# A change to a kernel

A Trainium2 kernel in raw Bass. Each change is traced through the code before it is run; then its result is given, and at the end why.

## The inputs

From the reference program:

~~~python
kernel_name = 'mk_conv_attn_hybrid_d2_conv_nchw512_r2_e1adaa'
~~~

The reference program's inputs, by name, type and shape:

~~~text
x: float32 [4, 256, 32, 32]
L0_conv_wk: float32 [128, 256]
L0_conv_bk: float32 [128]
L0_conv_wv: float32 [128, 256]
L0_conv_bv: float32 [128]
L0_conv_wq: float32 [128, 256]
L0_conv_bq: float32 [128]
L0_conv_wwg: float32 [128, 128]
L0_conv_bn1_g: float32 [128]
L0_conv_bn1_b: float32 [128]
L0_conv_bn1_m: float32 [128]
L0_conv_bn1_v: float32 [128]
L0_conv_wout: float32 [256, 128]
L0_conv_bout: float32 [256]
L0_conv_bn2_g: float32 [256]
L0_conv_bn2_b: float32 [256]
L0_conv_bn2_m: float32 [256]
L0_conv_bn2_v: float32 [256]
L1_attn_w_qkv: float32 [256, 768]
L1_attn_w_out: float32 [256, 256]
L1_attn_b_out: float32 [256]
L1_ffn_Wr: float32 [256, 8]
L1_ffn_W1: float32 [8, 256, 1024]
L1_ffn_b1: float32 [8, 1024]
L1_ffn_W2: float32 [8, 1024, 256]
L1_ffn_b2: float32 [8, 256]
~~~

## The kernel

This version passes the check below. Parts that the changes do not touch are left out, as marked.

~~~python
from contextlib import ExitStack
import concourse.bass as bass
from concourse import mybir
F32 = mybir.dt.float32
F16 = mybir.dt.float16
I32 = mybir.dt.int32
ALU = mybir.AluOpType
ACT = mybir.ActivationFunctionType
X_AXIS = mybir.AxisListType.X
P = 128
B, C, N = 4, 256, 1024
CC = C // P
NT = N // P
HALF = 512
IC = 128
HEADS, D = 8, 32
GH = 4
GROUPS = HEADS // GH
QK_ROWS = 3 * D
E, HID = 8, 1024
HC = HID // P
TT = 256
TILES = (2 * B * N) // TT + E - 1
REGION = B * N + TT
TABLE = TILES + 1
LOADS = 26
WSCALE = 64.0
MSCALE = 64.0
WE = 8192
BIG = 3.0e38
EPS = 1e-5
LOAD_GROUP = 16 * 10
MAX_FROM, MAX_EACH = 4, 3
MAX_AT = [[n for n in range(32) if MAX_FROM + n // MAX_EACH == st] for st in range(16)]
FREE = 1
PLACES = ("tk_made st_res1 ln1_kept pv_made fT_made st_v st_res0 rT_kept_v listed "
          "hs_kept st_out0 st_out1 f_kept qhi_kept qlo_kept vt_kept_a vt_kept_v idx_kept "
          "nrm_kept y_kept f_out st_q0 st_q1 y_made st_y0 st_y1 "
          "")
def hybrid_block(nc, x, wk, bk, wv, bv, wq, bq, wwg, bn1_g, bn1_b, bn1_m, bn1_v, wout, bout,
                 bn2_g, bn2_b, bn2_m, bn2_v, w_qkv, w_out, b_out, wr, w1, b1, w2, b2, out):
    ctx = ExitStack()
    def sem(name):
        return ctx.enter_context(nc.semaphore(name))
    def scratch(name, shape, dt):
        return nc.dram_tensor(name, shape, dt, kind="Internal").ap()
    q_hi_d, q_lo_d = scratch("q_hi_d", (B * C, N), F16), scratch("q_lo_d", (B * C, N), F16)
    k_hi_d, k_lo_d = scratch("k_hi_d", (B * C, N), F16), scratch("k_lo_d", (B * C, N), F16)
    v_d = scratch("v_d", (B * N, C), F32)
    res0_d = scratch("res0_d", (B * N, C), F32)
    res1_d = scratch("res1_d", (B * N, C), F32)
    list_d = scratch("list_d", (E * REGION, 2 * C), F16)
    y_d = scratch("y_d", (TILES * TT, C), F32)
    last_d = scratch("last_d", (P, WE), F16)
    with ctx:
        def sb(name, shape, dt):
            return ctx.enter_context(nc.sbuf_tensor(name, shape, dt))
        WB = sb("WB", [P, E, WE], F16)
        WORK = sb("WORK", [P, 17664], F32)
        PP = [ctx.enter_context(nc.psum_tensor(f"PP{i}", [P, 2 * HALF], F32)) for i in range(4)]
        identf = sb("identf", [P, P], F32)
        ident16 = sb("ident16", [P, P], F16)
        below16 = sb("below16", [P, P], F16)
        ones16 = sb("ones16", [P, P], F16)
        onesf = sb("onesf", [P, D], F32)
        wr16 = sb("wr16", [P, CC, 2, E], F16)
        b1c = sb("b1c", [P, E, HC], F32)
        vec = sb("vec", [P, 32], F32)
        small = sb("small", [P, 8, 8], F32)
        bst = sb("bst", [P, NT, 6], F32)
        mv = sb("mv", [P, NT, 2], F32)
        nmax = sb("nmax", [P, NT], F32)
        rsum = sb("rsum", [P, NT], F32)
        rinv = sb("rinv", [P, NT], F32)
        mxp = sb("mxp", [P, 16, 2], F32)
        mx = sb("mx", [P, 2, 16], F32)
        nmr = sb("nmr", [16, P], F16)
        w8 = sb("w8", [P, E], F32)
        ebase = sb("ebase", [P, E], F32)
        pick1 = sb("pick1", [P, B * NT, E], F32)
        pick2 = sb("pick2", [P, B * NT, E], F32)
        rank = sb("rank", [P, B * NT, E], F32)
        gate1 = sb("gate1", [P, B * NT], F32)
        gate2 = sb("gate2", [P, B * NT], F32)
# ... lines 85 to 89 left out
        def word_view(a, n):
            return WORK[:, a:a + n]
        o = [0]
        def take(n):
            o[0] += n
            assert o[0] <= 17664
            return word_view(o[0] - n, n)
        X = take(2048).rearrange("p (c n) -> p c n", c=CC)
        QV = take(2048)
# ... lines 99 to 101 left out
        PA = take(3072)
        prob = [PA[:, i * N:(i + 1) * N] for i in range(3)]
        y1 = PA[:, 0:N]
        VT = PA[:, 0:2048].rearrange("p (t c) -> p t c", t=NT)
        tok = take(2048).rearrange("p (t c) -> p t c", t=NT)
        QS = take(2048)
# ... lines 108 to 124 left out
        QP = take(4096).bitcast(F16).rearrange("p (u f h n) -> p u f h n", u=2, f=2, h=GH)
        KP = take(4096).bitcast(F16).rearrange("p (u h n) -> p u h n", u=2, h=GH)
        VV = take(2048).rearrange("p (u j d) -> p u j d", u=2, j=NT)
        OS = take(2048).rearrange("p (g n) -> p g n", g=GROUPS)
        rin = take(512)
        t1 = take(2048).rearrange("p (t c) -> p t c", t=NT)
        rows = take(2048).bitcast(F16).rearrange("p (t s c) -> p t s c", t=NT, s=2)
        wo_sb = take(512).rearrange("p (c n) -> p c n", c=CC)
        LASTW = WB[:, E - 1, :]
        PR = LASTW.bitcast(F32).rearrange("p (u h n) -> p u h n", u=2, h=GH)
        ln32 = LASTW[:, 0:4096].bitcast(F32).rearrange("p (t c) -> p t c", t=NT)
        lnr = LASTW[:, 4096:8192].rearrange("p (t s n) -> p t s n", t=NT, s=4)
        o[0] = 0
        xs = [take(512).bitcast(F16).rearrange("p (a s c) -> p a s c", a=2, s=2) for _ in range(2)]
        xT = [take(512).bitcast(F16).rearrange("p (s n) -> p s n", s=4) for _ in range(2)]
        hid = [take(2048).rearrange("p (k n) -> p k n", k=HC) for _ in range(2)]
        hs = [take(2048).bitcast(F16).rearrange("p (s k n) -> p s k n", s=2, k=HC) for _ in range(2)]
        ysb = [take(512).rearrange("p (a c) -> p a c", a=2) for _ in range(2)]
        b2b = take(2048).rearrange("p (e c) -> p e c", e=E)
        zero = take(512).bitcast(F16).rearrange("p (a c) -> p a c", a=2)
        TB = take(2048)
        cnt, lists = TB[:, 0:8], TB[:, 8:16]
        incl, start = TB[:, 16:24], TB[:, 24:32]
        thr = TB[:, 32:48]
        seq, seqc = TB[:, 48:88], TB[:, 88:128]
        te, tk = TB[:, 128:168], TB[:, 168:208]
        one8 = TB[:, 208:216]
        cmp = TB[:, 256:256 + TABLE * E].rearrange("p (s e) -> p s e", s=TABLE)
        big = TB[:, 640:640 + 256].rearrange("p (t e) -> p t e", e=E)
        big2 = TB[:, 896:896 + 256].rearrange("p (t e) -> p t e", e=E)
        tile_e = TB[:, 1152:1152 + TABLE].bitcast(I32)
        tile_row = TB[:, 1192:1192 + TABLE].bitcast(I32)
        zrow = TB[:, 1232:1240].bitcast(I32)
        zrowf = TB[:, 1240:1248]
        slot = TB[:, 1248:1312].bitcast(I32).rearrange("p (k t) -> p k t", k=2)
        slotf = TB[:, 1312:1376].rearrange("p (k t) -> p k t", k=2)
        slot_now = TB[:, 1376:1392].bitcast(I32).rearrange("p (k t) -> p k t", k=2)
        o[0] = 0
        yg = [take(2048).rearrange("p (k t c) -> p k t c", k=2, t=4) for _ in range(2)]
        tf = [take(1024).rearrange("p (t c) -> p t c", t=4) for _ in range(2)]
        ob = [take(1024).rearrange("p (c n) -> p c n", c=CC) for _ in range(2)]
        def hidden_bank(k):
            return PP[k // 2 % 2][:, (k % 2) * HALF:(k % 2) * HALF + TT]
        def turned_bank(u):
            return PP[3][:, u * HALF:(u + 1) * HALF].bitcast(F16)
        S = {}
        def s(name):
            if name not in S:
                S[name] = sem(name)
            return S[name]
        for name in ("ld_w ld_x pool_const pe_prep dve_prep act_prep mv_prep "
                     "q_made v_made k_made q_kept v_kept k_kept sc_made max_kept exp_kept ks_kept "
                     "av_made y1_kept cv_made cv_kept x1_kept tk_made tk_kept_a tk_kept_v stat_kept "
                     "sd_kept ln_kept lnT_made lnT_kept_a lnT_kept_v qk_made qhi_kept qlo_kept vt_made "
                     "vt_kept_a vt_kept_v res0_kept st_res0 st_v st_q0 st_q1 "
                     "ld_stage0 ld_stage1 scaled split_hi split_lo st_last wts_split "
                     "ld_g0 ld_g1 ld_nm00 ld_nm01 ld_nm10 ld_nm11 st_made e_kept pv_made nrm_kept "
                     "c_made c_kept nm_kept nmT_made nmr_kept ld_wo ld_res0 pr_made t1_kept stat1_kept "
                     "sd1_kept ln1_kept hi_kept rows_kept rT_made rT_kept_a rT_kept_v lg_made pick_kept "
                     "gexp_kept rk_made idx_kept st_list st_res1 phase_b cnt_made table_kept zero_kept "
                     "ld_last ld_b2 st_zero ld_xs0 ld_xs1 xT_made xT_kept h_made h_kept hs_kept "
                     "y_made y_kept st_y0 st_y1 slot_kept idx_now ld_y0 ld_y1 ld_t0 ld_t1 f_kept "
                     "fT_made f_out st_out0 st_out1 kone_kept scatter_on gather_on listed").split():
            s(name)
        block = ctx.enter_context(nc.Block())
        BQ, BV, BK, G1, BB1, M1, V1, S1, BE1 = range(9)
        BO, G2, BB2, M2, V2, S2, BE2 = (10 + 2 * i for i in range(7))
        @block.sync
        def _(sp):
            for name in PLACES.split():
                sp.sem_inc(s(name), FREE)
            col = lambda a: a.rearrange("(p o) -> p o", o=1)
            n_w = 0
            for dst, src in ((wq_raw, wq), (wv_raw, wv), (wk_raw, wk),
                             (wo_raw, wout.rearrange("(c p) i -> p c i", p=P)), (wwg_raw, wwg),
                             (wqkv_sb, w_qkv.rearrange("(c p) n -> p c n", p=P)),
                             (wr_raw, wr.rearrange("(c p) e -> p c e", p=P)),
                             (bob, b_out.rearrange("(o c) -> o c", o=1).broadcast_to((P, C))),
                             (b1_raw, b1.rearrange("e (k p) -> (e k) p", p=P)),
                             (vec[:, BQ:BQ + 1], col(bq)), (vec[:, BV:BV + 1], col(bv)),
                             (vec[:, BK:BK + 1], col(bk)), (vec[:, G1:G1 + 1], col(bn1_g)),
                             (vec[:, BB1:BB1 + 1], col(bn1_b)), (vec[:, M1:M1 + 1], col(bn1_m)),
                             (vec[:, V1:V1 + 1], col(bn1_v)),
                             *((vec[:, at + c:at + c + 1], col(src[c * P:(c + 1) * P]))
                               for at, src in ((BO, bout), (G2, bn2_g), (BB2, bn2_b), (M2, bn2_m), (V2, bn2_v))
                               for c in range(CC))):
                sp.dma_start(dst, src).then_inc(s("ld_w"), 16)
                n_w += 1
            assert n_w == LOADS
            xv = x.rearrange("b (c p) h w -> b p c (h w)", p=P)
            qk_d = ((q_hi_d, q_lo_d), (k_hi_d, k_lo_d))
            with sp.Fori(0, B) as b:
                sp.wait_ge(s("tk_made"), FREE + b * 2)
                sp.dma_start(X, xv[bass.ds(b, 1)].rearrange("o p c n -> p (o c) n")).then_inc(s("ld_x"), 16)
                sp.wait_ge(s("res0_kept"), b + 1)
                sp.dma_start(res0_d[bass.ds(b * N, N), :].rearrange("(t p) c -> p t c", p=P), tok)\
                  .then_inc(s("st_res0"), 16)
                for u in range(4):
                    sp.wait_ge(s("qlo_kept"), FREE + b * 4 + (u + 1))
                    for k in range(2):
                        dst = qk_d[u // 2][k][bass.ds(b * C + (u % 2) * P, P), :]
                        sp.dma_start(dst, qs[:, u % 2, k, :]).then_inc(s(f"st_q{u % 2}"), 16)
                sp.wait_ge(s("vt_kept_a"), FREE + b + 1)
                sp.wait_ge(s("vt_kept_v"), FREE + b + 1)
                sp.dma_start(v_d[bass.ds(b * N, N), :].rearrange("(t p) c -> p t c", p=P), VT)\
                  .then_inc(s("st_v"), 16)
            sp.wait_ge(s("st_res0"), FREE + 16 * B)
            sp.wait_ge(s("st_q0"), FREE + 64 * B)
            sp.wait_ge(s("st_q1"), FREE + 64 * B)
            sp.wait_ge(s("st_v"), FREE + 16 * B)
            sp.wait_ge(s("vt_made"), 2 * B)
            sp.wait_ge(s("split_lo"), 32)
            sp.dma_start(wo_sb, w_out.rearrange("(c p) n -> p c n", p=P)).then_inc(s("ld_wo"), 16)
            def load_group(b, g, par):
                ld = s(f"ld_g{par}")
                row = b * C + g * P
                for r, src in enumerate((q_hi_d, q_hi_d, q_lo_d)):
                    part = src[bass.ds(row, P), :].rearrange("(h d) (f n) -> d h f n", d=D, f=2)
                    for f in range(2):
                        sp.dma_start(QP[r * D:(r + 1) * D, par, f], part[:, :, f, :]).then_inc(ld, 16)
                for r, src in enumerate((k_hi_d, k_lo_d, k_hi_d)):
                    part = src[bass.ds(row, P), :].rearrange("(h d) n -> d h n", d=D)
                    sp.dma_start(KP[r * D:(r + 1) * D, par], part).then_inc(ld, 16)
                sp.dma_start(VV[:, par], v_d[bass.ds(b * N, N), g * P:(g + 1) * P]
                             .rearrange("(j p) d -> p j d", p=P)).then_inc(ld, 16)
            def store_max(par, f, b_next):
                sp.wait_ge(s("nmr_kept"), b_next)
                sp.dma_start(QP[QK_ROWS:QK_ROWS + 1, par, f].rearrange("o h n -> o (h n)"),
                             nmr[:, :]).then_inc(s(f"ld_nm{par}{f}"), 16)
            load_group(0, 0, 0)
            store_max(0, 0, 1)
            store_max(0, 1, 2)
            with sp.Fori(0, B) as b:
                batches, first_token = sp.snap(FREE + b), sp.snap(b * N)
                sp.wait_ge(s("st_res1"), FREE + b * 16)
                sp.wait_ge(s("ln1_kept"), batches)
                sp.dma_start(t1, res0_d[bass.ds(first_token, N), :].rearrange("(t p) c -> p t c", p=P))\
                  .then_inc(s("ld_res0"), 16)
                for g in range(GROUPS):
                    sp.wait_ge(s("pv_made"), FREE + b * 32 + g * 16)
                    if g == 0:
                        load_group(b, 1, 1)
                    else:
                        load_group((b + 1) % B, 0, 0)
                    for f in range(2):
                        store_max(1 - g, f, b * 4 + (2 * g + f + 3))
                sp.wait_ge(s("t1_kept"), b + 1)
                sp.dma_start(res1_d[bass.ds(b * N, N), :].rearrange("(t p) c -> p t c", p=P), t1)\
                  .then_inc(s("st_res1"), 16)
            sp.wait_ge(s("st_res1"), FREE + 16 * B)
            sp.wait_ge(s("st_last"), 16)
            sp.wait_ge(s("phase_b"), 1)
            sp.dma_start(LASTW, last_d[:, :]).then_inc(s("ld_last"), 16)
            sp.dma_start(b2b, b2.rearrange("(o e) c -> o e c", o=1).broadcast_to((P, E, C)))\
              .then_inc(s("ld_b2"), 16)
            sp.wait_ge(s("table_kept"), 1)
            sp.wait_ge(s("zero_kept"), 1)
            for e in range(E):
                r = sp.value_load(zrow[0:1, e:e + 1], min_val=0, max_val=E * REGION - TT)
                sp.dma_start(list_d[bass.ds(r, TT), :].rearrange("(a p) c -> p a c", p=P), zero)\
                  .then_inc(s("st_zero"), 16)
            sp.wait_ge(s("st_zero"), 16 * E)
            sp.wait_ge(s("st_list"), 16 * 2 * NT * B)
            def load_rows(t, u, n_before):
                r = sp.value_load(tile_row[0:1, t], min_val=0, max_val=E * REGION - TT)
                sp.dma_start(xs[u], list_d[bass.ds(r, TT), :].rearrange("(a p) (s c) -> p a s c", p=P, s=2))\
                  .then_inc(s(f"ld_xs{u}"), 16)
            load_rows(slice(0, 1), 0, 0)
            load_rows(slice(1, 2), 1, 0)
            with sp.Fori(0, (TILES - 1) // 2) as i:
                for u in range(2):
                    sp.wait_ge(s("xT_made"), i * 2 + (u + 1))
                    if u == 0:
                        load_rows(bass.ds(i * 2 + 2, 1), u, None)
                    else:
                        load_rows(bass.ds(i * 2 + 3, 1), u, None)
                    sp.wait_ge(s("y_kept"), FREE + i * 2 + (u + 1))
                    sp.dma_start(y_d[bass.ds(i * (2 * TT) + u * TT, TT), :]
                                 .rearrange("(a p) c -> p a c", p=P), ysb[u]).then_inc(s(f"st_y{u}"), 16)
            sp.wait_ge(s("y_kept"), FREE + TILES)
            sp.dma_start(y_d[(TILES - 1) * TT:TILES * TT, :].rearrange("(a p) c -> p a c", p=P), ysb[0])\
              .then_inc(s("st_y0"), 16)
            ov = out.rearrange("b (c p) h w -> b p c (h w)", p=P)
            with sp.Fori(0, B) as b:
                for f in range(2):
                    sp.wait_ge(s("fT_made"), FREE + b * 2)
                    sp.dma_start(tf[f], res1_d[bass.ds(b * N + f * HALF, HALF), :]
                                 .rearrange("(t p) c -> p t c", p=P)).then_inc(s(f"ld_t{f}"), 16)
                for f in range(2):
                    sp.wait_ge(s("f_out"), FREE + b * 2 + (f + 1))
                    sp.dma_start(ov[bass.ds(b, 1), :, :, f * HALF:(f + 1) * HALF]
                                 .rearrange("o p c n -> p (o c) n"), ob[f]).then_inc(s(f"st_out{f}"), 16)
# ... lines 317 to 319 left out
        def _(pool):
            def one_where(m, op, base):
                pool.affine_select(out=m[:, :], in_=m[:, :], compare_op=op, fill=1.0, base=base,
                                   pattern=[[-1, P]], channel_multiplier=1)
# ... lines 324 to 334 left out
            pool.drain()
            pool.sem_inc(s("pool_const"), 1)
            parts = []
            for e in [E - 1] + list(range(E - 1)):
# ... lines 339 to 343 left out
            def load_part(i):
                dst = stage[:, i % 2, :]
                if parts[i][2] >= 2 * CC * HID:
                    dst = dst.rearrange("p (k n) -> p k n", k=4)
                pool.dma_start(dst, parts[i][1]).then_inc(s(f"ld_stage{i % 2}"), 16)
# ... lines 349 to 364 left out
            with pool.Fori(0, B) as b:
                pool.wait_ge(s("idx_kept"), FREE + b + 1)
                pool.sem_inc(s("scatter_on"), 1)
                for t in range(NT):
                    for k in range(2):
# ... lines 370 to 372 left out
                pool.wait_ge(s("st_list"), (b + 1) * (16 * 2 * NT))
                pool.sem_inc(s("listed"), 1)
            pool.wait_ge(s("phase_b"), 1)
            pool.wait_ge(s("st_res1"), FREE + 16 * B)
            pool.wait_ge(s("st_list"), 16 * 2 * NT * B)
            for k in range(B * N // TT):
# ... lines 379 to 382 left out
            pool.drain()
            pool.sem_inc(s("zero_kept"), 1)
            pool.wait_ge(s("slot_kept"), 1)
            pool.wait_ge(s("st_y0"), FREE + 16 * ((TILES + 1) // 2))
            pool.wait_ge(s("st_y1"), FREE + 16 * (TILES // 2))
            with pool.Fori(0, B) as b:
                pool.wait_ge(s("idx_now"), b + 1)
                for f in range(2):
                    pool.wait_ge(s("f_kept"), FREE + b * 2)
                    pool.sem_inc(s("gather_on"), 1)
                    for t in range(4):
                        for k in range(2):
# ... lines 395 to 399 left out
        def _(act):
# ... lines 401 to 403 left out
            with act.Fori(0, B) as b:
                act.wait_ge(s("q_made"), b + 1)
                act.activation(q_sb, PP[0][:, :], ACT.Identity, bias=vec[:, BQ:BQ + 1]).then_inc(s("q_kept"), 1)
                act.wait_ge(s("st_v"), FREE + b * 16)
                for i in range(NT):
                    act.wait_ge(s("max_kept"), b * NT + (i + 1))
                    if i >= 3:
                        act.wait_ge(s("av_made"), b * NT + (i - 2))
                    act.activation(prob[i % 3], PP[i % 3][:, :], ACT.Exp, bias=nmax[:, i:i + 1],
                                   accum_out=rsum[:, i:i + 1]).then_inc(s("exp_kept"), 1)
                for c in range(CC):
                    act.wait_ge(s("cv_kept"), b * 2 + (c + 1))
                    act.activation(X[:, c], X[:, c], ACT.Relu, bias=vec[:, BE2 + c:BE2 + c + 1])\
                       .then_inc(s("x1_kept"), 1)
                act.wait_ge(s("tk_made"), FREE + b * 2 + 1)
                act.wait_ge(s("st_res0"), FREE + b * 16)
                act.activation(tok[:, 0:4], PP[2][:, :].rearrange("p (t c) -> p t c", t=4), ACT.Copy)\
                   .then_inc(s("tk_kept_a"), 1)
                act.wait_ge(s("stat_kept"), b + 1)
                act.activation(small[:, 2], small[:, 1], ACT.Sqrt).then_inc(s("sd_kept"), 1)
                act.wait_ge(s("lnT_made"), b * 2 + 1)
                act.activation(lnT[:, 0], PP[0][:, :], ACT.Copy).then_inc(s("lnT_kept_a"), 1)
                for u in range(4):
                    act.wait_ge(s("qk_made"), b * 4 + (u + 1))
                    if u >= 2:
                        act.wait_ge(s(f"st_q{u % 2}"), FREE + b * 64 + 32)
                    act.activation(qs[:, u % 2, 0], PP[(u + 2) % 4][:, :], ACT.Copy,
                                   scale=C ** -0.5 if u < 2 else 1.0).then_inc(s("qhi_kept"), 1)
                act.wait_ge(s("vt_made"), b * 2 + 1)
                act.activation(VT[:, 0:4], PP[2][:, :].rearrange("p (t c) -> p t c", t=4), ACT.Copy)\
                   .then_inc(s("vt_kept_a"), 1)
            with act.Fori(0, B) as b:
                act.wait_ge(s("rT_kept_v"), FREE + b)
                for g in range(GROUPS):
                    for st in range(16):
                        if st < 2:
                            act.wait_ge(s("pv_made"), FREE + b * 32 + g * 16)
                        else:
                            act.wait_ge(s("pv_made"), FREE + b * 32 + (g * 16 + st - 1))
                        for pr in range(2):
                            act.wait_ge(s("st_made"), b * 64 + (g * 32 + st * 2 + pr + 1))
                            act.activation(PR[:, st % 2, 2 * pr:2 * pr + 2], PP[pr][:, :]
                                           .rearrange("p (h n) -> p h n", h=2), ACT.Exp).then_inc(s("e_kept"), 1)
                act.wait_ge(s("stat1_kept"), b + 1)
                act.activation(small[:, 2], small[:, 1], ACT.Sqrt).then_inc(s("sd1_kept"), 1)
                act.wait_ge(s("ln1_kept"), FREE + b + 1)
                act.wait_ge(s("listed"), FREE + b)
                act.activation(rows[:, :, 0, :], ln32, ACT.Copy).then_inc(s("hi_kept"), 1)
                act.wait_ge(s("rT_made"), b * 2 + 1)
                act.activation(lnr[:, 0:4], PP[2][:, :].bitcast(F16).rearrange("p (t s n) -> p t s n", t=4, s=4),
                               ACT.Copy).then_inc(s("rT_kept_a"), 1)
                act.wait_ge(s("pick_kept"), b + 1)
                act.activation(rs[:, 2], rs[:, 2], ACT.Exp, scale=1.0 / WSCALE).then_inc(s("gexp_kept"), 1)
            act.wait_ge(s("table_kept"), 1)
            def gelus(t, u, at):
                e = act.value_load(tile_e[0:1, at], min_val=0, max_val=E - 1)
                for k in range(HC):
                    act.wait_ge(s("h_made"), t * HC + (k + 1))
                    act.activation(hid[u][:, k], hidden_bank(k), ACT.Gelu,
                                   bias=b1c[:, bass.ds(e, 1), k], scale=1.0 / WSCALE)\
                       .then_inc(s("h_kept"), 1)
            gelus(0, 0, slice(0, 1))
            with act.Fori(0, (TILES - 1) // 2) as i:
                for u in (1, 0):
                    act.wait_ge(s("hs_kept"), FREE + i * 8 + (0 if u else 4))
                    gelus(i * 2 + (1 if u else 2), u, bass.ds(i * 2 + (1 if u else 2), 1))
            with act.Fori(0, B) as b:
                for f in range(2):
                    act.wait_ge(s("fT_made"), FREE + b * 2 + (f + 1))
                    act.wait_ge(s(f"st_out{f}"), FREE + b * 16)
                    act.activation(ob[f], PP[f][:, :].rearrange("p (c n) -> p c n", c=CC), ACT.Copy)\
                       .then_inc(s("f_out"), 1)
        @block.tensor
        def _(pe):
            def product(dst, pairs, sem_name=None):
                for n, (lhsT, rhs) in enumerate(pairs):
                    mm = pe.matmul(dst, lhsT, rhs, start=(n == 0), stop=(n == len(pairs) - 1))
                if sem_name:
                    mm.then_inc(s(sem_name), 1)
            pe.wait_ge(s("pool_const"), 1)
            pe.wait_ge(s("ld_w"), 16 * LOADS)
            for c in range(CC):
                cols = slice(c * P, (c + 1) * P)
                pe.transpose(PP[0][:, c * P:(c + 1) * P], wq_raw[:, cols], identf[:, :])
                pe.transpose(PP[0][:, 256 + c * P:256 + (c + 1) * P], wv_raw[:, cols], identf[:, :])
                pe.transpose(PP[0][:, 512 + c * P:512 + (c + 1) * P], wo_raw[:, c], identf[:, :])
            pe.transpose(PP[0][:, 896:896 + E * HC], b1_raw, identf[0:E * HC, 0:E * HC])
            pe.transpose(PP[0][:, 768:896], wwg_raw, identf[:, :]).then_inc(s("pe_prep"), 1)
            pe.wait_ge(s("dve_prep"), 1)
            for c in range(CC):
                product(PP[1][:, c * P:(c + 1) * P], [(wk_raw[:, c * P:(c + 1) * P], wwgT)])
            product(PP[1][:, 512:640], [(bkr, wwgT)], "pe_prep")
            pe.wait_ge(s("dve_prep"), 2)
            with pe.Fori(0, B) as b:
                def halves(dst, w, src, sem_name):
                    for h in range(2):
                        n = slice(h * HALF, (h + 1) * HALF)
                        product(dst[:, n], [(w(c), src[:, c, n]) for c in range(CC)],
                                sem_name if h else None)
# ... lines 503 to 512 left out
                def scores(i):
                    if i == 0:
                        pe.wait_ge(s("q_kept"), b + 1)
                        pe.wait_ge(s("v_kept"), b + 1)
                    elif i == 2:
                        pe.wait_ge(s("k_kept"), b + 1)
                    elif i >= 3:
                        pe.wait_ge(s("exp_kept"), b * NT + (i - 2))
                    for h in range(2):
                        product(PP[i % 3][:, h * HALF:(h + 1) * HALF],
                                [(v_sb[:, i * P:(i + 1) * P], q_sb[:, h * HALF:(h + 1) * HALF])],
                                "sc_made" if h else None)
                def weigh(i):
                    pe.wait_ge(s("exp_kept"), b * NT + (i + 1))
                    pe.wait_ge(s("ks_kept"), b * NT + (i + 1))
                    if i == 0:
                        pe.wait_ge(s("vt_kept_v"), FREE + b)
                    for h in range(2):
                        mm = pe.matmul(PP[3][:, h * HALF:(h + 1) * HALF], kTs[:, i % 3],
                                       prob[i % 3][:, h * HALF:(h + 1) * HALF],
                                       start=(i == 0), stop=(i == NT - 1))
                    mm.then_inc(s("av_made"), 1)
# ... lines 535 to 545 left out
                for t in range(NT):
# ... lines 547 to 551 left out
                    if t % 4 == 3:
                        mm.then_inc(s("tk_made"), 1)
                for c in range(CC):
                    for t in range(NT):
# ... lines 556 to 569 left out
            def max_pair(n, par, base):
                f, h, i = n // 16, n // 4 % 4, n % 4
                for k in range(2):
                    at = 2 * n + k
                    if not isinstance(base, int) or at >= 2:
                        pe.wait_ge(s("c_kept"), base + (at - 1))
                    mm = pe.matmul(PP[3][:, k * HALF:(k + 1) * HALF],
                                   QP[0:QK_ROWS, par, f, h, i * P:(i + 1) * P],
                                   KP[0:QK_ROWS, par, h, k * HALF:(k + 1) * HALF], start=True, stop=True)
                    mm.then_inc(s("c_made"), 1)
            def max_row(f, n_half):
                pe.wait_ge(s("nm_kept"), n_half)
                pe.transpose(PP[3][0:16, 0:P], mx[:, f], identf[:, :]).then_inc(s("nmT_made"), 1)
            pe.wait_ge(s("ld_g0"), LOAD_GROUP)
            for n in range(32):
                if n == 16:
                    max_row(0, 1)
                    pe.wait_ge(s("nmr_kept"), 1)
                max_pair(n, 0, 0)
            max_row(1, 2)
            with pe.Fori(0, B) as b:
                pe.wait_ge(s("idx_kept"), FREE + b)
                for g in range(GROUPS):
                    def weigh_heads(st):
                        f, j = st // 8, st % 8
                        pe.wait_ge(s("e_kept"), b * 64 + (g * 32 + st * 2 + 2))
                        if j == 0:
                            pe.wait_ge(s("nrm_kept"), FREE + b * 4 + (g * 2 + f))
                        for h in range(GH):
                            pe.matmul(PP[2][h * D:(h + 1) * D, 0:HALF], VV[:, g, j, h * D:(h + 1) * D],
                                      PR[:, st % 2, h], start=(j == 0), stop=(j == 7))
                        for h in range(GH):
                            mm = pe.matmul(PP[2][h * D:(h + 1) * D, HALF:2 * HALF], onesf[:, :],
                                           PR[:, st % 2, h], start=(j == 0), stop=(j == 7))
                        mm.then_inc(s("pv_made"), 1)
                    for st in range(16):
                        f, j = st // 8, st % 8
# ... lines 607 to 621 left out
                        for n in MAX_AT[st]:
                            if n == 0:
                                pe.wait_ge(s(f"ld_g{1 - g}"), b * LOAD_GROUP + LOAD_GROUP * (g + 1))
                            if n == 16:
                                max_row(0, b * 4 + (2 * g + 3))
                                pe.wait_ge(s("nmr_kept"), b * 4 + (2 * g + 3))
                            max_pair(n, 1 - g, b * 128 + 64 * (g + 1))
                    weigh_heads(15)
                    max_row(1, b * 4 + (2 * g + 4))
                pe.wait_ge(s("nrm_kept"), FREE + b * 4 + 4)
                pe.wait_ge(s("ld_wo"), 16)
                for t in range(NT):
                    product(PP[t // 4][:, (t % 4) * C:(t % 4 + 1) * C],
                            [(OS[:, c, t * P:(t + 1) * P], wo_sb[:, c]) for c in range(CC)],
                            "pr_made" if t % 4 == 3 else None)
                pe.wait_ge(s("rows_kept"), b + 1)
                pe.wait_ge(s("nmr_kept"), b * 4 + 6)
                for t in range(NT):
                    for q in range(4):
# ... lines 641 to 645 left out
                for t in range(NT):
                    if t == 0:
                        pe.wait_ge(s("rT_kept_a"), b + 1)
                    if t == 4:
                        pe.wait_ge(s("rT_kept_v"), FREE + b + 1)
                    product(PP[0][:, t * 2 * E:(t + 1) * 2 * E],
                            [(lnr[:, t, q], wr16[:, q % 2].rearrange("p s e -> p (s e)")) for q in range(4)],
# ... lines 653 to 661 left out
            def expert(at):
                return pe.value_load(tile_e[0:1, at], min_val=0, max_val=E - 1)
            def weights(e, off, n):
                return WB[:, bass.ds(e, 1), off:off + n].rearrange("p o n -> p (o n)")
            def turn(t, u, n_load):
                pe.wait_ge(s(f"ld_xs{u}"), n_load)
                if not (isinstance(t, int) and t < 2):
                    pe.wait_ge(s("xT_kept"), t - 1)
                for q in range(4):
                    for a in range(2):
                        at = q * TT + a * P
                        mm = pe.transpose(turned_bank(u)[:, at:at + P],
                                          xs[u][:, a, q // 2, (q % 2) * P:(q % 2 + 1) * P], ident16[:, :])
                mm.then_inc(s("xT_made"), 1)
            MEET = ((0, 0), (0, 1), (1, 0))
            def first(t, u, e):
                pe.wait_ge(s("xT_kept"), t + 1)
                for k in range(HC):
                    if not (isinstance(t, int) and k < 4):
                        pe.wait_ge(s("h_kept"), t * HC + (k - 3))
                    product(hidden_bank(k),
                            [(weights(e, (w * CC + c) * HID + k * P, P), xT[u][:, d * CC + c])
                             for w, d in MEET for c in range(CC)], "h_made")
            def second(t, u, e):
                pe.wait_ge(s("hs_kept"), FREE + t * 4 + 4)
                for a in range(2):
                    product(PP[2][:, u * HALF + a * C:u * HALF + (a + 1) * C],
                            [(hs[u][:, d, k, a * P:(a + 1) * P], weights(e, 2 * CC * HID + (w * HC + k) * C, C))
                             for w, d in MEET for k in range(HC)], "y_made" if a else None)
            turn(0, 0, 16)
            first(0, 0, expert(slice(0, 1)))
            turn(1, 1, 16)
            with pe.Fori(0, (TILES - 1) // 2) as i:
# ... lines 695 to 698 left out
                turn(i * 2 + 2, 0, i * 16 + 32)
                pe.wait_ge(s("y_kept"), FREE + i * 2)
                second(i * 2, 0, e0)
                first(i * 2 + 2, 0, e2)
                turn(i * 2 + 3, 1, i * 16 + 32)
                pe.wait_ge(s("y_kept"), FREE + i * 2)
                second(i * 2 + 1, 1, e1)
            pe.wait_ge(s("y_kept"), FREE + TILES - 2)
            second(TILES - 1, 0, expert(slice(TILES - 1, TILES)))
            with pe.Fori(0, B) as b:
                for f in range(2):
                    pe.wait_ge(s("f_kept"), FREE + b * 2 + (f + 1))
                    pe.wait_ge(s("f_out"), FREE + b * 2)
                    for c in range(CC):
                        for t in range(4):
                            mm = pe.transpose(PP[f][:, c * HALF + t * P:c * HALF + (t + 1) * P],
                                              tf[f][:, t, c * P:(c + 1) * P], identf[:, :])
                    mm.then_inc(s("fT_made"), 1)
        @block.vector
        def _(dve):
            def per_tile(a):
                return a.unsqueeze(2).broadcast_to((P, a.shape[1], E))
            def per_expert(a, n):
                return a.unsqueeze(1).broadcast_to((P, n, E))
# ... lines 723 to 751 left out
            dve.drain()
            dve.sem_inc(s("dve_prep"), 1)
            def statistics(src, out_sem):
                for t in range(NT):
                    dve.bn_stats(bst[:, t], src[:, t])
                dve.drain()
                for t in range(NT):
                    dve.bn_aggr(mv[:, t], bst[:, t])
                dve.drain()
                dve.tensor_scalar(small[:, 1], mv[:, :, 1], EPS, None, ALU.add).then_inc(s(out_sem), 1)
            with dve.Fori(0, B) as b:
# ... lines 763 to 768 left out
                def scale_keys(i):
                    dve.wait_ge(s("exp_kept"), b * NT + (i + 1))
                    dve.reciprocal(rinv[:, i:i + 1], rsum[:, i:i + 1])
                    dve.drain()
                    if i >= 3:
                        dve.wait_ge(s("av_made"), b * NT + (i - 2))
                    dve.tensor_scalar(kTs[:, i % 3], kT[:, i * P:(i + 1) * P], rinv[:, i:i + 1], None,
                                      ALU.mult).then_inc(s("ks_kept"), 1)
# ... lines 777 to 788 left out
                for c in range(CC):
                    dve.wait_ge(s("cv_made"), b * 2 + (c + 1))
                    dve.scalar_tensor_tensor(out=X[:, c], in0=PP[c][:, :], scalar=vec[:, S2 + c:S2 + c + 1],
                                             in1=X[:, c], op0=ALU.mult, op1=ALU.add).then_inc(s("cv_kept"), 1)
                dve.wait_ge(s("tk_made"), FREE + b * 2 + 2)
                dve.wait_ge(s("st_res0"), FREE + b * 16)
                dve.tensor_copy(tok[:, 4:8], PP[3][:, :].rearrange("p (t c) -> p t c", t=4))\
                   .then_inc(s("tk_kept_v"), 1)
# ... lines 797 to 801 left out
                dve.drain()
                dve.wait_ge(s("st_q0"), FREE + b * 64)
                dve.wait_ge(s("st_q1"), FREE + b * 64)
                for t in range(NT):
                    dve.tensor_scalar(ln[:, t], tok[:, t], mv[:, t, 0:1], small[:, 3, t:t + 1],
# ... lines 807 to 818 left out
                dve.tensor_copy(VT[:, 4:8], PP[3][:, :].rearrange("p (t c) -> p t c", t=4))\
                   .then_inc(s("vt_kept_v"), 1)
            for name, n in (("st_v", 16), ("st_q0", 64), ("st_q1", 64), ("st_res0", 16)):
                dve.wait_ge(s(name), FREE + n * B)
            dve.memset(KP[QK_ROWS:QK_ROWS + 1], MSCALE).then_inc(s("kone_kept"), 1)
            def reduce_pair(n, base):
                for k in range(2):
                    dve.wait_ge(s("c_made"), base + (2 * n + k + 1))
                    dve.tensor_reduce(mxp[:, n % 16, k:k + 1], PP[3][:, k * HALF:(k + 1) * HALF], X_AXIS,
                                      ALU.max).then_inc(s("c_kept"), 1)
            def join_halves(f, sem_row, n_row, n_half):
                dve.drain()
                dve.tensor_reduce(mx[:, f], mxp[:, :, :], X_AXIS, ALU.max, negate=True)
                dve.drain()
                dve.tensor_scalar(mx[:, f], mx[:, f], 1.0 / MSCALE, None, ALU.mult).then_inc(s("nm_kept"), 1)
                dve.wait_ge(s("nmT_made"), n_half)
                if sem_row:
                    dve.wait_ge(s(sem_row), n_row)
                dve.tensor_copy(nmr[:, :], PP[3][0:16, 0:P]).then_inc(s("nmr_kept"), 1)
            for n in range(32):
                reduce_pair(n, 0)
                if n == 15:
                    join_halves(0, None, 0, 1)
            join_halves(1, "ld_nm00", 16, 2)
            with dve.Fori(0, B) as b:
                for g in range(GROUPS):
                    def normalise(f):
                        dve.wait_ge(s("pv_made"), FREE + b * 32 + (g * 16 + 8 * f + 8))
                        dve.reciprocal(rin, PP[2][:, HALF:2 * HALF])
                        dve.drain()
                        dve.tensor_tensor(OS[:, g, f * HALF:(f + 1) * HALF], PP[2][:, 0:HALF], rin, ALU.mult)\
                           .then_inc(s("nrm_kept"), 1)
                    for st in range(16):
                        if st == 8:
                            normalise(0)
                        for n in MAX_AT[st]:
                            reduce_pair(n, b * 128 + 64 * (g + 1))
                            if n == 15:
                                join_halves(0, f"ld_nm{g}1", b * 16 + 16, b * 4 + (2 * g + 3))
                    normalise(1)
                    join_halves(1, f"ld_nm{1 - g}0", b * 16 + 16 * (g + 1), b * 4 + (2 * g + 4))
                dve.wait_ge(s("ld_res0"), b * 16 + 16)
                for h in range(2):
                    dve.wait_ge(s("pr_made"), b * 2 + (h + 1))
                    dve.tensor_tensor(t1[:, 4 * h:4 * h + 4], PP[h][:, :].rearrange("p (t c) -> p t c", t=4),
                                      t1[:, 4 * h:4 * h + 4], ALU.add)
                dve.drain()
                dve.sem_inc(s("t1_kept"), 1)
                statistics(t1, "stat1_kept")
                dve.wait_ge(s("sd1_kept"), b + 1)
                dve.reciprocal(small[:, 3], small[:, 2])
                dve.drain()
                for t in range(NT):
                    dve.tensor_scalar(ln32[:, t], t1[:, t], mv[:, t, 0:1], small[:, 3, t:t + 1],
                                      ALU.subtract, ALU.mult)
                dve.drain()
                dve.sem_inc(s("ln1_kept"), 1)
                dve.wait_ge(s("hi_kept"), b + 1)
                dve.tensor_tensor(rows[:, :, 1, :], ln32, rows[:, :, 0, :], ALU.subtract)\
                   .then_inc(s("rows_kept"), 1)
                dve.wait_ge(s("rT_made"), b * 2 + 2)
                dve.tensor_copy(lnr[:, 4:8], PP[3][:, :].bitcast(F16).rearrange("p (t s n) -> p t s n", t=4, s=4))\
                   .then_inc(s("rT_kept_v"), 1)
                logit, oh1, oh2, val, rest, rk, tmp = [rt[:, i] for i in range(7)]
                dve.wait_ge(s("lg_made"), b + 1)
                dve.tensor_copy(tmp, PP[0][:, 0:NT * 2 * E].rearrange("p (t s e) -> p t s e", t=NT, s=2)[:, :, 1])
                dve.drain()
                dve.tensor_tensor(logit, PP[0][:, 0:NT * 2 * E]
                                  .rearrange("p (t s e) -> p t s e", t=NT, s=2)[:, :, 0], tmp, ALU.add)
                dve.drain()
                def largest(src, top, one_hot):
                    dve.tensor_reduce(top, src, X_AXIS, ALU.max)
                    dve.drain()
                    dve.tensor_tensor(val, src, per_tile(top), ALU.is_equal)
                    dve.drain()
                    dve.tensor_tensor(val, val, per_expert(w8[:, :], NT), ALU.mult)
                    dve.drain()
                    dve.tensor_reduce(rs[:, 3], val, X_AXIS, ALU.max)
                    dve.drain()
                    dve.tensor_tensor(one_hot, per_expert(w8[:, :], NT), per_tile(rs[:, 3]), ALU.is_equal)
                    dve.drain()
                largest(logit, rs[:, 0], oh1)
                dve.scalar_tensor_tensor(out=rest, in0=oh1, scalar=-BIG, in1=logit, op0=ALU.mult, op1=ALU.add)
                dve.drain()
                largest(rest, rs[:, 1], oh2)
                dve.tensor_tensor(rs[:, 2], rs[:, 1], rs[:, 0], ALU.subtract)
                dve.tensor_tensor(pick16[:, :, :], oh1, oh2, ALU.add)
                dve.drain()
                for t in range(NT):
                    dve.tensor_tensor(cum16[:, t + 1], cum16[:, t], pick16[:, t], ALU.add)
                    dve.drain()
                dve.sem_inc(s("pick_kept"), 1)
                dve.tensor_copy(pick1[:, bass.ds(b * NT, NT), :], oh1)
                dve.tensor_copy(pick2[:, bass.ds(b * NT, NT), :], oh2)
# ... lines 913 to 931 left out
                dve.drain()
                dve.wait_ge(s("listed"), FREE + b)
                dve.tensor_copy(idx[:, :, :], rs[:, 0:2]).then_inc(s("idx_kept"), 1)
            dve.wait_ge(s("idx_kept"), FREE + B)
            dve.sem_inc(s("phase_b"), 1)
            dve.wait_ge(s("zero_kept"), 1)
            dve.wait_ge(s("cnt_made"), 1)
# ... lines 939 to 972 left out
            dve.drain()
            dve.sem_inc(s("table_kept"), 1)
            dve.tensor_scalar(start, start, float(TT), None, ALU.mult)
            dve.drain()
# ... lines 977 to 984 left out
            dve.drain()
            dve.sem_inc(s("slot_kept"), 1)
            def keep_turned(t, u):
                dve.wait_ge(s("xT_made"), t + 1)
                dve.tensor_copy(xT[u].rearrange("p s n -> p (s n)"), turned_bank(u)).then_inc(s("xT_kept"), 1)
            def split_hidden(t, u):
                for j in range(HC // 2):
                    dve.wait_ge(s("h_kept"), t * HC + (2 * j + 2))
                    k = slice(2 * j, 2 * j + 2)
                    dve.tensor_copy(hs[u][:, 0, k], hid[u][:, k])
                    dve.drain()
                    dve.tensor_tensor(hs[u][:, 1, k], hid[u][:, k], hs[u][:, 0, k], ALU.subtract)\
                       .then_inc(s("hs_kept"), 1)
            def keep_output(t, u, n_store, e):
                dve.wait_ge(s("y_made"), FREE + t + 1)
                if n_store is not None:
                    dve.wait_ge(s(f"st_y{u}"), FREE + n_store)
                dve.scalar_tensor_tensor(
                    out=ysb[u], in0=PP[2][:, u * HALF:(u + 1) * HALF].rearrange("p (a c) -> p a c", a=2),
                    scalar=1.0 / WSCALE, in1=b2b[:, bass.ds(e, 1), :].broadcast_to((P, 2, C)),
                    op0=ALU.mult, op1=ALU.add).then_inc(s("y_kept"), 1)
            def expert(at):
                return dve.value_load(tile_e[0:1, at], min_val=0, max_val=E - 1)
# ... lines 1008 to 1010 left out
            with dve.Fori(0, (TILES - 1) // 2) as i:
                e0 = expert(bass.ds(i * 2, 1))
                e1 = expert(bass.ds(i * 2 + 1, 1))
                dve.wait_ge(s("y_made"), FREE + i * 2)
                split_hidden(i * 2 + 1, 1)
                keep_turned(i * 2 + 2, 0)
                keep_output(i * 2, 0, i * 16, e0)
                dve.wait_ge(s("y_made"), FREE + i * 2 + 1)
                split_hidden(i * 2 + 2, 0)
                keep_turned(i * 2 + 3, 1)
# ... lines 1021 to 1039 left out
_INS = ["x", "L0_conv_wk", "L0_conv_bk", "L0_conv_wv", "L0_conv_bv", "L0_conv_wq", "L0_conv_bq",
# ... lines 1041 to 1044 left out
_OUTS = [((4, 256, 32, 32), "float32")]
def kernel(**inputs):
# ... lines 1047 to 1052 left out
    for name in _INS:
        a = _np.ascontiguousarray(inputs[name])
        arrays[f"in_{name}_dram"] = a
        args.append(nc.dram_tensor(f"in_{name}_dram", a.shape, _mybir.dt.from_np(a.dtype), kind="ExternalInput").ap())
    for i, (shape, dtype) in enumerate(_OUTS):
        dt = _mybir.dt.from_np(_np.dtype(dtype))
        args.append(nc.dram_tensor(f"out_{i}_dram", shape, dt, kind="ExternalOutput").ap())
# ... lines 1060 to 1063 left out
~~~

## The check

Each version is built for the chip and then run in the instruction-level simulator with its race detector on. The run must end, and the outputs must be finite and agree with the reference within bounds. A version can fail by a data race, a semaphore race, a deadlock, NaN or inf, wrong values, a read of memory that it has not written, or a refusal by the build. The simulator fills memory that was never written with NaN and refuses most reads of bytes that still belong to an earlier tile.

## Change 1, to the kernel above

~~~diff
--- before.py
+++ after.py
@@ -33,10 +33,9 @@
 MAX_FROM, MAX_EACH = 4, 3
 MAX_AT = [[n for n in range(32) if MAX_FROM + n // MAX_EACH == st] for st in range(16)]
 FREE = 1
-PLACES = ("tk_made st_res1 ln1_kept pv_made fT_made st_v st_res0 rT_kept_v listed "
+PLACES = ("tk_made st_res1 pv_made fT_made st_v st_res0 rT_kept_v listed "
           "hs_kept st_out0 st_out1 f_kept qhi_kept qlo_kept vt_kept_a vt_kept_v idx_kept "
-          "nrm_kept y_kept f_out st_q0 st_q1 y_made st_y0 st_y1 "
-          "")
+          "nrm_kept y_kept f_out st_q0 st_q1 y_made st_y0 st_y1")
 def hybrid_block(nc, x, wk, bk, wv, bv, wq, bq, wwg, bn1_g, bn1_b, bn1_m, bn1_v, wout, bout,
                  bn2_g, bn2_b, bn2_m, bn2_v, w_qkv, w_out, b_out, wr, w1, b1, w2, b2, out):
     ctx = ExitStack()
@@ -179,7 +178,7 @@
                      "vt_kept_a vt_kept_v res0_kept st_res0 st_v st_q0 st_q1 "
                      "ld_stage0 ld_stage1 scaled split_hi split_lo st_last wts_split "
                      "ld_g0 ld_g1 ld_nm00 ld_nm01 ld_nm10 ld_nm11 st_made e_kept pv_made nrm_kept "
-                     "c_made c_kept nm_kept nmT_made nmr_kept ld_wo ld_res0 pr_made t1_kept stat1_kept "
+                     "c_made c_kept nm_kept nmT_made nmr_kept ld_wo ld_res0 pr_made stat1_kept "
                      "sd1_kept ln1_kept hi_kept rows_kept rT_made rT_kept_a rT_kept_v lg_made pick_kept "
                      "gexp_kept rk_made idx_kept st_list st_res1 phase_b cnt_made table_kept zero_kept "
                      "ld_last ld_b2 st_zero ld_xs0 ld_xs1 xT_made xT_kept h_made h_kept hs_kept "
@@ -255,10 +254,8 @@
             store_max(0, 0, 1)
             store_max(0, 1, 2)
             with sp.Fori(0, B) as b:
-                batches, first_token = sp.snap(FREE + b), sp.snap(b * N)
                 sp.wait_ge(s("st_res1"), FREE + b * 16)
-                sp.wait_ge(s("ln1_kept"), batches)
-                sp.dma_start(t1, res0_d[bass.ds(first_token, N), :].rearrange("(t p) c -> p t c", p=P))\
+                sp.dma_start(t1, res0_d[bass.ds(b * N, N), :].rearrange("(t p) c -> p t c", p=P))\
                   .then_inc(s("ld_res0"), 16)
                 for g in range(GROUPS):
                     sp.wait_ge(s("pv_made"), FREE + b * 32 + g * 16)
@@ -268,7 +265,7 @@
                         load_group((b + 1) % B, 0, 0)
                     for f in range(2):
                         store_max(1 - g, f, b * 4 + (2 * g + f + 3))
-                sp.wait_ge(s("t1_kept"), b + 1)
+                sp.wait_ge(s("ln1_kept"), b + 1)
                 sp.dma_start(res1_d[bass.ds(b * N, N), :].rearrange("(t p) c -> p t c", p=P), t1)\
                   .then_inc(s("st_res1"), 16)
             sp.wait_ge(s("st_res1"), FREE + 16 * B)
@@ -446,7 +443,7 @@
                                            .rearrange("p (h n) -> p h n", h=2), ACT.Exp).then_inc(s("e_kept"), 1)
                 act.wait_ge(s("stat1_kept"), b + 1)
                 act.activation(small[:, 2], small[:, 1], ACT.Sqrt).then_inc(s("sd1_kept"), 1)
-                act.wait_ge(s("ln1_kept"), FREE + b + 1)
+                act.wait_ge(s("ln1_kept"), b + 1)
                 act.wait_ge(s("listed"), FREE + b)
                 act.activation(rows[:, :, 0, :], ln32, ACT.Copy).then_inc(s("hi_kept"), 1)
                 act.wait_ge(s("rT_made"), b * 2 + 1)
@@ -863,7 +860,6 @@
                     dve.tensor_tensor(t1[:, 4 * h:4 * h + 4], PP[h][:, :].rearrange("p (t c) -> p t c", t=4),
                                       t1[:, 4 * h:4 * h + 4], ALU.add)
                 dve.drain()
-                dve.sem_inc(s("t1_kept"), 1)
                 statistics(t1, "stat1_kept")
                 dve.wait_ge(s("sd1_kept"), b + 1)
                 dve.reciprocal(small[:, 3], small[:, 2])
~~~

### Trace

1. The diff, hunk by hunk.
 - `PLACES` loses `ln1_kept` (and an empty string piece), so that semaphore no longer gets the initial `sem_inc` of `FREE`.
 - The creation list loses `t1_kept`.
 - SP, second `Fori`: both `sp.snap` values and the wait on `ln1_kept` before the `t1` load go. The source index becomes `bass.ds(b * N, N)`.
 - SP, end of the same trip: the wait before the `res1_d` store changes from `t1_kept >= b + 1` to `ln1_kept >= b + 1`.
 - ACT: the threshold before the `rows[:, :, 0, :]` copy changes from `FREE + b + 1` to `b + 1`.
 - DVE: `dve.sem_inc(s("t1_kept"), 1)` goes, and the `dve.drain()` before it stays.
 - Buffers touched: `t1` (2048 words of `WORK`), `res0_d`, `res1_d`, `ln32`. No PSUM bank is touched.

2. Values of `ln1_kept`. The printed increments are now only `dve.sem_inc(s("ln1_kept"), 1)`, once per trip. Its value is 0 before b=0, 1 after b=0, 3 after b=2 and 4 after b=3. ACT waits for 1, 2, 3, 4. Earlier the count ran 1, 2, 3, 4, 5 against waits of 2, 3, 4, 5. Each ACT wait is thus met by the same DVE increment as before. One engine increments it, so no second source can satisfy a wait.

3. Did a stale `FREE` threshold on `ln1_kept` survive? The printed waits are the SP load wait (removed), the SP store wait (`b + 1`) and the ACT wait (`b + 1`). `FREE + b + 1` would have asked for 5 at b=3 and hung, but that line was edited. Some engine lines are left out (pe, dve and pool ranges), so a use there cannot be read. The printed lines show none, and the same holds for `t1_kept`: its only increment and its only wait both disappear. A name missing from the list would be created lazily by `s()`, and no printed line still asks for it.

4. Does the load of trip b overwrite `t1` while DVE still reads trip b-1?
 - DVE reads `t1` in `statistics(t1, ...)` (`bn_stats`) and in the eight `dve.tensor_scalar(ln32[:, t], t1[:, t], ...)`. Then come `dve.drain()` and the increment of `ln1_kept`.
 - SP at the end of trip 0 waits `ln1_kept >= 1` and only then issues the store. Trip 1's load comes later on that same SP sequencer, so its issue follows the wait. At trip 1 the reads of trip 0 have finished.
 - At b=3 the load follows trip 2's wait for 3.
 - The removed wait for `FREE + b` said the same thing. The moved wait closes this write-after-read.

5. Does the load overwrite `t1` while the store still reads it? Both are DMAs, and the Trainium skill's DMA page states that two DMAs on one engine or queue are not ordered and that only the full completion count is. The line `sp.wait_ge(s("st_res1"), FREE + b * 16)` stays: b=0 waits for 1, given by SP itself; b=1 waits for 17, which is 1 plus all 16 of the store in trip 0; b=3 waits for 49. Only one `st_res1` DMA is in flight at a time, so a later transfer cannot fill the count. This closes it.

6. Is the store's source complete? The two additions write `t1[:, 4 * h:4 * h + 4]`, followed by the retained `dve.drain()`. `statistics` reads `t1` on the same engine, still behind that drain. The store waits for `ln1_kept`, a later point on DVE than the old increment. No printed DVE line writes `t1` between the additions and that increment, so the stored bytes are the same sum. `tensor_scalar` into `ln32` writes `LASTW`, not `t1`. While the store reads `t1`, DVE may go on to `rows` and the routing, where `t1` is not an output in the printed lines (913 to 931 are left out and unchanged).

7. First trip. At b=0 the old wait was `ln1_kept >= 1`, met by SP's own initial increment, so it ordered nothing. Phase A protection of those words comes from the waits before `load_group(0, 0, 0)`, which are untouched.

8. Can the later store wait form a cycle? To reach `ln1_kept` in trip b, DVE needs:
 - `ld_res0 >= b * 16 + 16`: the load is issued at the start of the same SP trip, ahead of the new wait.
 - `pr_made`: PE needs `nrm_kept` (DVE, earlier) and `ld_wo` (earlier SP DMA).
 - `sd1_kept`: ACT needs `stat1_kept`, which DVE gives first.
 - In `join_halves(1, ...)` at g=1, `ld_nm00 >= b * 16 + 32`: at b=0 that is 32, 16 from the prologue plus 16 from `store_max(0, 0, 5)` in this trip, issued before the new wait.
 - SP's last `store_max(0, 1, b * 4 + 6)` needs `nmr_kept` 6 at b=0, from DVE's last `join_halves` (2 + 4), before the additions.
 ACT's `listed` wait comes after `sd1_kept` has been given, so it does not hold DVE's `ln1_kept`. There is no cycle.

9. What SP delays into the next trip. At b=1, g=0 DVE's `join_halves(0, "ld_nm01", 32, ...)` needs 16 plus 16 from trip 0, already issued. The group PE begins with at b=1 was loaded by `load_group(1, 0, 0)` in trip 0. The next `load_group(b, 1, 1)` follows `ln1_kept`, which DVE reaches without it. The last trip behaves alike: b=3 waits for 4, stores, then `st_res1 >= 65` closes the loop.

10. End of phase. Pool waits `st_res1 >= FREE + 16 * B` = 65 = 1 + 64, still reached. SP's reload of `LASTW` and the overwrite of low `WORK` words sit behind `st_res1` and `phase_b`. DVE gives `phase_b` after all its trips. The phase-C load of `res1_d` is also behind that SP wait for 65.

11. Build. `bass.ds(b * N, N)` is already used for `res1_d` and `v_d` on SP, and `b + 1` thresholds occur there too. Without the snaps fewer values are held. Rows reach 3*1024+1023 = 4095 of 4096. There is one semaphore fewer and no new memory.

12. Weighing. The riskiest access is the `t1` load at b≥1 over words that DVE and the store read. It is closed by `sp.wait_ge(s("ln1_kept"), b + 1)` before the previous store, together with the `st_res1` wait. The counts match on ACT and SP, and no cycle arises. What remains is an unseen use in the omitted lines. The forecast is a pass.

Verdict before the run: it passes the check (chance of passing: 96 in 100).

### Result

The version passed the check.

## Why change 1 passed

A near version deadlocked:

~~~text
DeadlockException: Deadlock detected!
simulate(): machine quiescent with 8 timeline(s) still parked — deadlock:
  Core 0: DVE waits for ACT, ACT waits for DVE.
  The program has branches, so an instruction said to be still to come may never run.
  Core 0: DVE is stuck at I-5807 (TensorTensor, kernel.py:874): hi_kept (Sem170) is 0 and must be >= 1. ACT I-1481 (Activation, kernel.py:449) would add 1, but comes 1 instruction after I-1480, where ACT is stuck.
  Core 0: ACT is stuck at I-1480 (EventSemaphore, just before kernel.py:449): ln1_kept (Sem169) is 1 and must be >= 2. DVE I-5804 (Drain, just before kernel.py:874) adds 1 on each pass of its loop, and DVE is stuck in that loop at I-5807.
[cut]
~~~

From that version to this one:

~~~diff
--- before.py
+++ after.py
@@ -36,6 +36,5 @@
 PLACES = ("tk_made st_res1 pv_made fT_made st_v st_res0 rT_kept_v listed "
           "hs_kept st_out0 st_out1 f_kept qhi_kept qlo_kept vt_kept_a vt_kept_v idx_kept "
-          "nrm_kept y_kept f_out st_q0 st_q1 y_made st_y0 st_y1 "
-          "")
+          "nrm_kept y_kept f_out st_q0 st_q1 y_made st_y0 st_y1")
 def hybrid_block(nc, x, wk, bk, wv, bv, wq, bq, wwg, bn1_g, bn1_b, bn1_m, bn1_v, wout, bout,
                  bn2_g, bn2_b, bn2_m, bn2_v, w_qkv, w_out, b_out, wr, w1, b1, w2, b2, out):
@@ -445,5 +444,5 @@
                 act.wait_ge(s("stat1_kept"), b + 1)
                 act.activation(small[:, 2], small[:, 1], ACT.Sqrt).then_inc(s("sd1_kept"), 1)
-                act.wait_ge(s("ln1_kept"), FREE + b + 1)
+                act.wait_ge(s("ln1_kept"), b + 1)
                 act.wait_ge(s("listed"), FREE + b)
                 act.activation(rows[:, :, 0, :], ln32, ACT.Copy).then_inc(s("hi_kept"), 1)
~~~

`ln1_kept` lost its initial `FREE` of 1 when it left `PLACES`. Its one printed source is now DVE's `dve.sem_inc(s("ln1_kept"), 1)`, so it reads 1, 2, 3, 4 after the four trips.

The easiest break was ACT's threshold before the `rows[:, :, 0, :]` copy. It had to become `act.wait_ge(s("ln1_kept"), b + 1)`, which asks for 1, 2, 3, 4. The near version kept `FREE + b + 1`. Its message says `ln1_kept` is 1 and must be >= 2. ACT I-1480 was parked there, so `hi_kept` stayed 0. DVE I-5807 needs `hi_kept` of 1 and could not reach its next increment. The rule is in the code and the message: each threshold must match the initial value and the increments made.

The removed SP load wait is replaced by order. SP waits `ln1_kept >= b + 1`, after DVE's last read of `t1` and its drain, before it stores. The next load comes later on the same sequencer. `sp.wait_ge(s("st_res1"), FREE + b * 16)` still holds that load until the store is complete. The Trainium skill's DMA page says only the full completion count gives that order. The later store wait closes no cycle, because DVE reaches `ln1_kept` without needing that store.

The trace in hindsight. The forecast was right. Steps 2 and 3 decided it: they matched ACT's 1, 2, 3, 4 to DVE's increments and named the hang that a leftover `FREE + b + 1` would give. Step 3 places that hang at b=3, "would have asked for 5 at b=3 and hung". The value 5 is right for b=3, but the hang comes first at b=0, where the wait asks for 2 and the count is 1, as the message shows. Steps 4, 5 and 8 closed the `t1` reuse and the cycle through `ld_nm00`, and their numbers recount correctly. Step 3 left open unseen uses of `ln1_kept` and `t1_kept` in omitted lines. The pass shows none that fails in the simulator. A chip run is not run.

To carry over. When a semaphore loses its initial increment, recompute every wait on it from the first trip, and for a wait removed from a loop find the later wait on the same engine that still orders the reuse of the buffer.
